# Top-k attention: rescheduling the ScalarE guess statistics for the first tile of each pair across loop trips, with matching prologue and tail counts

A Trainium2 kernel in raw Bass, reviewed for correctness before it was run.

## The reference

~~~python
import numpy as np
import jax
import jax.numpy as jnp
def _softmax(x, axis=-1):
    return jax.nn.softmax(x, axis=axis)
def _gelu(x):
    return jax.nn.gelu(x, approximate=True)
def _silu(x):
    return jax.nn.silu(x)
def _sigmoid(x):
    return jax.nn.sigmoid(x)
def _layernorm(x, axis=-1, eps=1e-05):
    m = jnp.mean(x, axis=axis, keepdims=True)
    v = jnp.var(x, axis=axis, keepdims=True)
    return (x - m) / jnp.sqrt(v + eps)
def _scatter_add(tgt, idx, src, axis=0):
    return tgt.at[idx].add(src)
def _segment_sum(src, seg, n):
    return jax.ops.segment_sum(src, seg, n)
kernel_name = 'mk_conv_seq_d2_conv_nchw512_r2_3fd8e4'
def setup_inputs(seed: int=0):
    np.random.seed(seed)
    _w = jnp.asarray
    def _rec_inputs():
        import jax
        import jax.numpy as jnp
        _gk = jax.random.key(seed)
        x = -0.0006537 + 1.001 * jax.random.normal(jax.random.fold_in(_gk, 1), (2, 256, 48, 48), jnp.float32)
        return x
    x = _rec_inputs()
    def _L0_conv_setup():
        import jax, jax.numpy as jnp
        import numpy as np
        HEADS = 8
        DHEAD = 32
        TOPK = 64
        EPS = 1e-05
        def _conv1x1(x, Wm, b):
            return jnp.einsum('bchw,oc->bohw', x, Wm) + b[None, :, None, None]
        def _batchnorm(y, g, b):
            m = y.mean(axis=(0, 2, 3), keepdims=True)
            v = y.var(axis=(0, 2, 3), keepdims=True)
            return (y - m) * jax.lax.rsqrt(v + EPS) * g[None, :, None, None] + b[None, :, None, None]
        def _forward(x, Wq, bq, Wk, bk, Wv, bv, Wo, bo, W1, b1, g1, be1, W2, b2, g2, be2):
            B, C, H, W = x.shape
            N = H * W
            def heads(y):
                return y.reshape(B, HEADS, DHEAD, N).transpose(0, 1, 3, 2)
            q = heads(_conv1x1(x, Wq, bq))
            k = heads(_conv1x1(x, Wk, bk))
            v = heads(_conv1x1(x, Wv, bv))
            scores = jnp.einsum('bhnd,bhmd->bhnm', q, k) * DHEAD ** (-0.5)
            kth = jax.lax.top_k(scores, TOPK)[0][..., -1:]
            masked = jnp.where(scores >= kth, scores, jnp.finfo(scores.dtype).min)
            attn = jax.nn.softmax(masked, axis=-1)
            o = jnp.einsum('bhnm,bhmd->bhnd', attn, v)
            o = o.transpose(0, 1, 3, 2).reshape(B, C, H, W)
            o = _conv1x1(o, Wo, bo) + x
            h1 = jax.nn.relu(_batchnorm(_conv1x1(o, W1, b1), g1, be1))
            h2 = _batchnorm(_conv1x1(h1, W2, b2), g2, be2)
            return h2 + o
        key = jax.random.key(seed)
        ks = jax.random.split(key, 20)
        B, C, H, W = (2, 256, 48, 48)
        MLP = 1024
        def w(k, shape, fan_in):
            return (jax.random.normal(k, shape, jnp.float32) / np.sqrt(fan_in)).astype(jnp.float32)
        x = jax.random.normal(ks[0], (B, C, H, W), jnp.float32)
        return {'x': x, 'Wq': w(ks[1], (C, C), C), 'bq': jnp.zeros((C,), jnp.float32), 'Wk': w(ks[2], (C, C), C), 'bk': jnp.zeros((C,), jnp.float32), 'Wv': w(ks[3], (C, C), C), 'bv': jnp.zeros((C,), jnp.float32), 'Wo': w(ks[4], (C, C), C), 'bo': jnp.zeros((C,), jnp.float32), 'W1': w(ks[5], (MLP, C), C), 'b1': jnp.zeros((MLP,), jnp.float32), 'g1': jnp.ones((MLP,), jnp.float32), 'be1': jnp.zeros((MLP,), jnp.float32), 'W2': w(ks[6], (C, MLP), MLP), 'b2': jnp.zeros((C,), jnp.float32), 'g2': jnp.ones((C,), jnp.float32), 'be2': jnp.zeros((C,), jnp.float32)}
    _L0_conv_all = _L0_conv_setup()
    _L0_conv_in = {k: v for k, v in _L0_conv_all.items() if k in ('Wq', 'bq', 'Wk', 'bk', 'Wv', 'bv', 'Wo', 'bo', 'W1', 'b1', 'g1', 'be1', 'W2', 'b2', 'g2', 'be2')}
    del _L0_conv_all
    def _L1_conv_setup():
        import jax, jax.numpy as jnp
        import numpy as np
        HEADS = 8
        DIM_HEAD = 32
        key = jax.random.key(seed)
        k1, k2, k3 = jax.random.split(key, 3)
        dim = 256
        hidden = HEADS * DIM_HEAD
        x = jax.random.normal(k1, (2, dim, 48, 48), dtype=jnp.float32)
        g = jnp.ones((1, dim, 1, 1), dtype=jnp.float32)
        w_qkv = jax.random.normal(k2, (hidden * 3, dim), dtype=jnp.float32) * dim ** (-0.5)
        w_out = jax.random.normal(k3, (dim, hidden), dtype=jnp.float32) * hidden ** (-0.5)
        b_out = jnp.zeros((dim,), dtype=jnp.float32)
        return {'x': x, 'g': g, 'w_qkv': w_qkv, 'w_out': w_out, 'b_out': b_out}
    _L1_conv_all = _L1_conv_setup()
    _L1_conv_in = {k: v for k, v in _L1_conv_all.items() if k in ('g', 'w_qkv', 'w_out', 'b_out')}
    del _L1_conv_all
    return {'x': x, 'L0_conv_Wq': _L0_conv_in['Wq'], 'L0_conv_bq': _L0_conv_in['bq'], 'L0_conv_Wk': _L0_conv_in['Wk'], 'L0_conv_bk': _L0_conv_in['bk'], 'L0_conv_Wv': _L0_conv_in['Wv'], 'L0_conv_bv': _L0_conv_in['bv'], 'L0_conv_Wo': _L0_conv_in['Wo'], 'L0_conv_bo': _L0_conv_in['bo'], 'L0_conv_W1': _L0_conv_in['W1'], 'L0_conv_b1': _L0_conv_in['b1'], 'L0_conv_g1': _L0_conv_in['g1'], 'L0_conv_be1': _L0_conv_in['be1'], 'L0_conv_W2': _L0_conv_in['W2'], 'L0_conv_b2': _L0_conv_in['b2'], 'L0_conv_g2': _L0_conv_in['g2'], 'L0_conv_be2': _L0_conv_in['be2'], 'L1_conv_g': _L1_conv_in['g'], 'L1_conv_w_qkv': _L1_conv_in['w_qkv'], 'L1_conv_w_out': _L1_conv_in['w_out'], 'L1_conv_b_out': _L1_conv_in['b_out']}
def reference(x, L0_conv_Wq, L0_conv_bq, L0_conv_Wk, L0_conv_bk, L0_conv_Wv, L0_conv_bv, L0_conv_Wo, L0_conv_bo, L0_conv_W1, L0_conv_b1, L0_conv_g1, L0_conv_be1, L0_conv_W2, L0_conv_b2, L0_conv_g2, L0_conv_be2, L1_conv_g, L1_conv_w_qkv, L1_conv_w_out, L1_conv_b_out):
    import jax
    import jax.numpy as jnp
    def _L0_conv_ref(x, Wq, bq, Wk, bk, Wv, bv, Wo, bo, W1, b1, g1, be1, W2, b2, g2, be2):
        import jax, jax.numpy as jnp
        import numpy as np
        HEADS = 8
        DHEAD = 32
        TOPK = 64
        EPS = 1e-05
        def _conv1x1(x, Wm, b):
            return jnp.einsum('bchw,oc->bohw', x, Wm) + b[None, :, None, None]
        def _batchnorm(y, g, b):
            m = y.mean(axis=(0, 2, 3), keepdims=True)
            v = y.var(axis=(0, 2, 3), keepdims=True)
            return (y - m) * jax.lax.rsqrt(v + EPS) * g[None, :, None, None] + b[None, :, None, None]
        def _forward(x, Wq, bq, Wk, bk, Wv, bv, Wo, bo, W1, b1, g1, be1, W2, b2, g2, be2):
            B, C, H, W = x.shape
            N = H * W
            def heads(y):
                return y.reshape(B, HEADS, DHEAD, N).transpose(0, 1, 3, 2)
            q = heads(_conv1x1(x, Wq, bq))
            k = heads(_conv1x1(x, Wk, bk))
            v = heads(_conv1x1(x, Wv, bv))
            scores = jnp.einsum('bhnd,bhmd->bhnm', q, k) * DHEAD ** (-0.5)
            kth = jax.lax.top_k(scores, TOPK)[0][..., -1:]
            masked = jnp.where(scores >= kth, scores, jnp.finfo(scores.dtype).min)
            attn = jax.nn.softmax(masked, axis=-1)
            o = jnp.einsum('bhnm,bhmd->bhnd', attn, v)
            o = o.transpose(0, 1, 3, 2).reshape(B, C, H, W)
            o = _conv1x1(o, Wo, bo) + x
            h1 = jax.nn.relu(_batchnorm(_conv1x1(o, W1, b1), g1, be1))
            h2 = _batchnorm(_conv1x1(h1, W2, b2), g2, be2)
            return h2 + o
        return _forward(x, Wq, bq, Wk, bk, Wv, bv, Wo, bo, W1, b1, g1, be1, W2, b2, g2, be2)
    def _L1_conv_ref(x, g, w_qkv, w_out, b_out):
        import jax, jax.numpy as jnp
        import numpy as np
        HEADS = 8
        DIM_HEAD = 32
        b, c, H, W = x.shape
        N = H * W
        scale = DIM_HEAD ** (-0.5)
        l2 = jnp.sqrt(jnp.sum(x * x, axis=1, keepdims=True))
        xn = x / jnp.maximum(l2, 1e-12) * g * float(c) ** 0.5
        qkv = jnp.einsum('oc,bchw->bohw', w_qkv, xn)
        q, k, v = jnp.split(qkv, 3, axis=1)
        rs = lambda t: t.reshape(b, HEADS, DIM_HEAD, N)
        q, k, v = (rs(q) * scale, rs(k), rs(v))
        sim = jnp.einsum('bhdi,bhdj->bhij', q, k)
        attn = jax.nn.softmax(sim, axis=-1)
        out = jnp.einsum('bhij,bhdj->bhdi', attn, v)
        out = out.reshape(b, HEADS * DIM_HEAD, H, W)
        return jnp.einsum('oc,bchw->bohw', w_out, out) + b_out[None, :, None, None] + x
    def _gn(v, G=32, eps=1e-05):
        B_, C_, H_, W_ = v.shape
        g = v.reshape(B_, G, C_ // G, H_, W_)
        m = jnp.mean(g, axis=(2, 3, 4), keepdims=True)
        s = jnp.var(g, axis=(2, 3, 4), keepdims=True)
        return ((g - m) / jnp.sqrt(s + eps)).reshape(v.shape)
    def _ln_c(v, eps=1e-06):
        m = jnp.mean(v, axis=1, keepdims=True)
        s = jnp.var(v, axis=1, keepdims=True)
        return (v - m) / jnp.sqrt(s + eps)
    def _ln_t(v, eps=1e-05):
        m = jnp.mean(v, axis=-1, keepdims=True)
        s = jnp.var(v, axis=-1, keepdims=True)
        return (v - m) / jnp.sqrt(s + eps)
    def _to_tokens(v):
        B_, C_, H_, W_ = v.shape
        return v.reshape(B_, C_, H_ * W_).transpose(0, 2, 1)
    def _from_tokens(t, like):
        B_, C_, H_, W_ = like.shape
        return t.transpose(0, 2, 1).reshape(B_, C_, H_, W_)
    x = _L0_conv_ref(x, L0_conv_Wq, L0_conv_bq, L0_conv_Wk, L0_conv_bk, L0_conv_Wv, L0_conv_bv, L0_conv_Wo, L0_conv_bo, L0_conv_W1, L0_conv_b1, L0_conv_g1, L0_conv_be1, L0_conv_W2, L0_conv_b2, L0_conv_g2, L0_conv_be2)
    x = _L1_conv_ref(x, L1_conv_g, L1_conv_w_qkv, L1_conv_w_out, L1_conv_b_out)
    return x
_drawn_inputs = setup_inputs
def setup_inputs(seed=0):
    import zlib
    import numpy as np
    out = dict(_drawn_inputs(seed))
    spreads = {'L0_conv_bq': (0.0, 0.1),
     'L0_conv_bk': (0.0, 0.1),
     'L0_conv_bv': (0.0, 0.1),
     'L0_conv_bo': (0.0, 0.1),
     'L0_conv_b1': (0.0, 0.1),
     'L0_conv_g1': (1.0, 0.2),
     'L0_conv_be1': (0.0, 0.1),
     'L0_conv_b2': (0.0, 0.1),
     'L0_conv_g2': (1.0, 0.2),
     'L0_conv_be2': (0.0, 0.1),
     'L1_conv_g': (1.0, 0.2),
     'L1_conv_b_out': (0.0, 0.1)}
    factors = {}
    for name, (base, spread) in spreads.items():
        noise = np.random.default_rng([zlib.crc32(name.encode()), seed]).standard_normal(out[name].shape)
        drawn = base * np.exp(spread * noise) if base else spread * noise
        out[name] = jnp.asarray(drawn.astype(out[name].dtype))
    for name, factor in factors.items():
        out[name] = (out[name] * factor).astype(out[name].dtype)
    return out
~~~

## The kernel before

This version passed the check below.

Parts that the change does not touch are left out, as marked.

~~~python
from contextlib import ExitStack
import numpy as np
import concourse.bass as bass
from concourse import mybir
F32 = mybir.dt.float32
F32R = mybir.dt.float32r
I32 = mybir.dt.int32
ALU = mybir.AluOpType
ACT = mybir.ActivationFunctionType
AX = mybir.AxisListType
P = 128
B, C, N = 2, 256, 48 * 48
KC = C // P
HEADS, D = 8, 32
MLP = 1024
MT = MLP // P
TOPK = 64
BN_EPS = 1e-5
SCALE = float(D) ** -0.5
BANK = 512
PAIR = 2 * P
PAIRS = N // PAIR
MCH = N // P
ALL_PAIRS = B * HEADS * PAIRS
CHUNK = 36
CHUNKS = N // CHUNK
KEEP = 3
REST = 8
ROUNDS = TOPK // 8
WINDOW = 24
FIRST_GUESS = 0.5326
AIM, STEP = 52, 0.0026
LOWEST = -3.0e38
STEEP = 2.0 ** 60
SCOLS = [(c, min(BANK, N - c)) for c in range(0, N, BANK)]
TGROUPS = [(m, min(4, MCH - m)) for m in range(0, MCH, 4)]
NTG = len(TGROUPS)
# ... lines 38 to 41 left out
def wait_alone(engine, semaphore, value):
    engine.wait_ge(semaphore, value)
    engine.sem_inc(Tally.semaphore, 1)
def constants(nc, ctx):
    sb = lambda name, shape, dt=F32: ctx.enter_context(nc.sbuf_tensor(name, shape, dt))
# ... lines 47 to 51 left out
    made = ctx.enter_context(nc.semaphore("constants_made"))
    Tally.semaphore = ctx.enter_context(nc.semaphore("waits_alone"))
# ... lines 54 to 69 left out
X_PIECES = [(0, 0, BANK), (0, BANK, N), (1, 0, N)]
# ... lines 71 to 76 left out
AHEAD_Q = 3
class Operands:
    def __init__(self, nc, ctx, layer):
        sb = lambda name, shape: ctx.enter_context(nc.sbuf_tensor(layer + name, shape, F32R))
        sem = lambda name: ctx.enter_context(nc.semaphore(layer + name))
# ... lines 82 to 85 left out
HEAD_TILES = B * MCH
# ... lines 87 to 99 left out
def project_heads(nc, xs, w, w_loaded, operands, q_parts, k_parts, v_all, x=None, weights=None, biases=None):
    CW = BANK
    NCH = B * N // CW
    ctx = ExitStack()
    with ctx:
        layer = "p0_" if biases else "p1_"
        sb = lambda name, shape, dt=F32: ctx.enter_context(nc.sbuf_tensor(layer + name, shape, dt))
        sem = lambda name: ctx.enter_context(nc.semaphore(layer + name))
        SLOTS = 4
        high = [sb(f"high{n}", [P, CW], F32R) for n in range(SLOTS)]
        rest = [sb(f"rest{n}", [P, CW], F32R) for n in range(SLOTS)]
        ps = [ctx.enter_context(nc.psum_tensor(f"{layer}ps{n}", [P, BANK], F32)) for n in range(SLOTS)]
        ps_v = [ctx.enter_context(nc.psum_tensor(f"{layer}ps_v{n}", [P, C], F32)) for n in range(2)]
# ... lines 113 to 121 left out
        FIRST_PIECES = 2 * KC * -(-N // CW)
        FIRST_LOADS_AFTER = FIRST_PIECES + 2 * SLOTS - 1
# ... lines 124 to 202 left out
def attention_top(nc, cst, operands, q_parts, k_parts, v_all, o_all, sums):
    ctx = ExitStack()
    with ctx:
        sb = lambda name, shape, dt=F32: ctx.enter_context(nc.sbuf_tensor("a_" + name, shape, dt))
        sem = lambda name: ctx.enter_context(nc.semaphore("a_" + name))
# ... lines 208 to 231 left out
        ps_s = ctx.enter_context(nc.psum_tensor("a_ps_s", [P, 5 * BANK], F32))
        ps_t = [ctx.enter_context(nc.psum_tensor(f"a_ps_t{n}", [P, BANK], F32)) for n in range(2)]
        ps_o = ctx.enter_context(nc.psum_tensor("a_ps_o", [P, BANK], F32))
        O_COL, FLAG_COL = PAIR, PAIR + 2 * D
        v_ready = sem("v_ready")
        buffers_set = sem("buffers_set")
        scores_done, scores_kept = sem("scores_done"), sem("scores_kept")
        tops_taken, dve_order = sem("tops_taken"), sem("dve_order")
        first_guessed, balance_ready = sem("first_guessed"), sem("balance_ready")
        doubt_ready, doubt_counted, any_ready = sem("doubt_ready"), sem("doubt_counted"), sem("any_ready")
# ... lines 242 to 245 left out
        HEAD_PAIRS = B * PAIRS
# ... lines 247 to 267 left out
        def _(pe):
            pe.sem_inc(parts_ready, 1)
            pe.sem_inc(o_kept, 1)
            def score(s, h, tile, first=False):
                ahead, s = divmod(s, HEAD_TILES)
                b, pair = s // MCH, s // 2
                if s % 2 == 0:
                    pe.wait_ge(q_loaded[pair % AHEAD_Q],
                               (h + ahead) * (32 * HEAD_PAIRS // AHEAD_Q) + 32 * (pair // AHEAD_Q + 1))
                if s % MCH == 0:
                    pe.wait_ge(k_loaded[b], (h + ahead) * 64 + 64)
                if not first:
                    pe.wait_ge(scores_kept, tile)
                for c, n in SCOLS:
                    last = pe.matmul(ps_s[:, c:c + n], q_ring[pair % AHEAD_Q][:, P * (s % 2):P * (s % 2) + P],
                                     k_stack[b][:, c:c + n], start=True, stop=True)
                last.then_inc(scores_done, 1)
            def turn(s, g, tile):
                if s % 2 == 1 or g >= 2:
                    pe.wait_ge(turned_kept, tile * NTG + g - 1)
                m0, n = TGROUPS[g]
                for m in range(n):
                    last = pe.transpose(ps_t[(NTG * s + g) % 2][:, P * m:P * m + P],
                                        probs[s % 2][:, P * (m0 + m):P * (m0 + m) + P], cst["ident"][:, :])
                last.then_inc(turned, 1)
            def weigh(s, g, tile):
                pe.wait_ge(turned_kept, tile * NTG + g + 1)
                m0, n = TGROUPS[g]
                for m in range(m0, m0 + n):
                    rows = slice(D * (m % 4), D * (m % 4) + D)
                    last = pe.matmul(ps_o[rows, P * (s % 2):P * (s % 2) + P], v_s[s // MCH][:, m, :], probs_t[:, m, :],
                                     start=m < 4, stop=m + 4 >= MCH)
                if g == NTG - 1:
                    last.then_inc(weighed, 1)
            def count_doubts(pair):
                pe.wait_ge(doubt_ready, pair + 1)
                pe.matmul(ps_o[0:1, FLAG_COL:FLAG_COL + 2], cst["ones"][:, 0:1], doubt[:, :], start=True, stop=True)
                for u in range(2):
                    last = pe.matmul(ps_o[0:1, FLAG_COL + 2:FLAG_COL + 3], cst["ones"][:, 0:1], doubt[:, u:u + 1],
                                     start=u == 0, stop=u == 1)
                last.then_inc(doubt_counted, 1)
            def add_quadrants(pair):
                pe.wait_ge(parts_ready, pair + 2)
                pe.wait_ge(o_kept, pair + 1)
                for u in range(2):
                    last = pe.matmul(ps_o[:, O_COL + D * u:O_COL + D * u + D], parts[:, P * u:P * u + P],
                                     cst["add_up"][:, :], start=True, stop=True)
                last.then_inc(added, 1)
            score(0, 0, 0, first=True)
            for s in range(1, 5):
                score(s, 0, s)
            count_doubts(0)
            with pe.Fori(0, HEADS) as h:
                for p in range(HEAD_PAIRS):
                    pair, tile = h * HEAD_PAIRS + p, h * HEAD_TILES + 2 * p
                    s = 2 * p
                    pe.wait_ge(probs_ready, tile + 1)
                    turn(s, 0, tile)
                    turn(s, 1, tile)
                    score(s + 5, h, tile + 5)
                    if p % PAIRS == 0:
                        pe.wait_ge(v_ready, h * B + p // PAIRS + 1)
                    pe.wait_ge(parts_ready, pair + 1)
                    weigh(s, 0, tile)
                    turn(s, 2, tile)
                    turn(s, 3, tile)
                    weigh(s, 1, tile)
                    turn(s, 4, tile)
                    weigh(s, 2, tile)
                    weigh(s, 3, tile)
                    pe.wait_ge(probs_ready, tile + 2)
                    turn(s + 1, 0, tile + 1)
                    weigh(s, 4, tile)
                    count_doubts(pair + 1)
                    turn(s + 1, 1, tile + 1)
                    turn(s + 1, 2, tile + 1)
                    weigh(s + 1, 0, tile + 1)
                    turn(s + 1, 3, tile + 1)
                    weigh(s + 1, 1, tile + 1)
                    turn(s + 1, 4, tile + 1)
                    for g in range(2, NTG):
                        weigh(s + 1, g, tile + 1)
                    add_quadrants(pair)
                    score(s + 6, h, tile + 6)
        @block.scalar
        def _(act):
            def keep_scores(s, tile):
                act.wait_ge(scores_done, tile + 1)
                act.activation(scores_all[:, s % 4, :], ps_s[:, 0:N], ACT.Copy).then_inc(scores_kept, 1)
            def exponentials(s, h, tile, parity):
                act.wait_ge(masked_ready, tile + 1)
                act.activation(probs[s % 2][:, :], probs[s % 2][:, :], ACT.Exp, scale=SCALE,
                               bias=minus_max[parity][:, s % 2:s % 2 + 1], accum_out=sums[:, s, cols(h, 1)]
                               ).then_inc(probs_ready, 1)
            def keep_turned(s, g, tile):
                m0, n = TGROUPS[g]
                act.wait_ge(turned, tile * NTG + g + 1)
                act.activation(probs_t[:, m0:m0 + n, :],
                               ps_t[(NTG * s + g) % 2][:, 0:n * P].rearrange("p (m q) -> p m q", q=P),
                               ACT.Copy).then_inc(turned_kept, 1)
            def penalty(u, parity):
                act.activation(probs[u][:, :], scores_all[:, 2 * parity + u, :], ACT.Relu, scale=-STEEP,
                               bias=steep_kth[parity][:, u:u + 1]).then_inc(penalty_ready, 1)
            def keep_any(pair):
                act.wait_ge(doubt_counted, pair + 1)
                act.activation(any_doubt[:, :].bitcast(F32), ps_o[0:1, FLAG_COL:FLAG_COL + 3],
                               ACT.Copy).then_inc(any_ready, 1)
            def guess_place(u, pair, parity):
                act.wait_ge(tops_taken, 2 * pair + u + 1)
                act.activation(weighted[:, u, :, :], top8[parity][:, u, 0:CHUNKS, 0:2], ACT.Identity,
                               scale=-FIRST_GUESS / CHUNKS, accum_out=minus_first[:, u:u + 1]).then_inc(first_guessed, 1)
                act.wait_ge(first_guessed, 2 * pair + u + 1)
                act.activation(compared[:, u, :, :], top8[parity][:, u, 0:CHUNKS, 0:KEEP], ACT.Sign,
                               bias=minus_first[:, u:u + 1], accum_out=balance[:, u:u + 1]).then_inc(balance_ready, 1)
            def finish(s, h, pair):
                act.wait_ge(added, pair + 1)
                act.activation(o_all[:, s:s + 2, cols(h * D, D)],
                               ps_o[:, O_COL:O_COL + 2 * D].rearrange("p (u d) -> p u d", d=D),
                               ACT.Copy).then_inc(o_kept, 1)
            for s in range(4):
                keep_scores(s, s)
            for u in range(2):
                guess_place(u, 0, 0)
            keep_any(0)
            act.wait_ge(kth_ready, 1)
            for u in range(2):
                penalty(u, 0)
            with act.Fori(0, HEADS) as h:
                for p in range(HEAD_PAIRS):
                    pair, tile, s, parity = h * HEAD_PAIRS + p, h * HEAD_TILES + 2 * p, 2 * p, p % 2
                    guess_place(0, pair + 1, 1 - parity)
                    exponentials(s, h, tile, parity)
                    keep_scores(s + 4, tile + 4)
                    guess_place(1, pair + 1, 1 - parity)
                    keep_turned(s, 0, tile)
                    keep_turned(s, 1, tile)
                    exponentials(s + 1, h, tile + 1, parity)
                    keep_turned(s, 2, tile)
                    keep_turned(s, 3, tile)
                    keep_turned(s, 4, tile)
                    keep_scores(s + 5, tile + 5)
                    keep_any(pair + 1)
                    keep_turned(s + 1, 0, tile + 1)
                    keep_turned(s + 1, 1, tile + 1)
                    act.wait_ge(kth_ready, pair + 2)
                    penalty(0, 1 - parity)
                    keep_turned(s + 1, 2, tile + 1)
                    keep_turned(s + 1, 3, tile + 1)
                    keep_turned(s + 1, 4, tile + 1)
                    penalty(1, 1 - parity)
                    act.wait_ge(weighed, tile + MCH + 3)
                    act.activation(parts[:, :], ps_o[:, 0:PAIR], ACT.Copy).then_inc(parts_ready, 1)
                    finish(s, h, pair)
        @block.gpsimd
        def _(pool):
            pool.sem_inc(weighed, MCH + 1)
            with pool.Fori(0, HEADS) as h:
                for p in range(HEAD_PAIRS):
                    tile = h * HEAD_TILES + 2 * p
                    if p % PAIRS == 0:
                        b = p // PAIRS
                        wait_alone(pool, weighed, h * HEAD_TILES + b * MCH + 1)
                        pool.tensor_copy(v_s[b][:, :, :],
                                         v_all[:, b * MCH:b * MCH + MCH, cols(h * D, D)]).then_inc(v_ready, 1)
                    for u in range(2):
                        pool.wait_ge(penalty_ready, tile + u + 1)
                        pool.tensor_tensor(probs[u][:, :], scores_all[:, 2 * (p % 2) + u, :], probs[u][:, :],
                                           ALU.subtract).then_inc(masked_ready, 1)
        @block.vector
        def _(dve):
            at = {"n": 0}
            def counted(instruction):
                at["n"] += 1
                instruction.then_inc(dve_order, 1)
                return at["n"]
            after = lambda n: dve.wait_ge(dve_order, n)
            def chunk_tops(tile, s, between=lambda c: None):
                wait_alone(dve, scores_kept, tile + 1)
                for c in range(CHUNKS):
                    last = dve.max(top8[s // 2 % 2][:, s % 2, c, :], scores_all[:, s % 4, CHUNK * c:CHUNK * c + CHUNK])
                    if c < CHUNKS - 1:
                        between(c)
                last.then_inc(tops_taken, 1)
            def prepare(pair, tops):
                wait_alone(dve, tops_taken, 2 * pair + 1)
                counted(dve.max(tops[:, 0, CHUNKS:CHUNKS + REST, 0], tops[:, 0, 0:CHUNKS, KEEP:8]))
                wait_alone(dve, tops_taken, 2 * pair + 2)
                counted(dve.max(tops[:, 1, CHUNKS:CHUNKS + REST, 0], tops[:, 1, 0:CHUNKS, KEEP:8]))
                counted(dve.tensor_reduce(extremes[:, :, :], tops[:, :, 0:CHUNKS, 0:8:7].rearrange("p u c k -> p u k c"),
                                          AX.X, ALU.max))
            def select(pair, tops):
                candidates = lambda u: tops[:, u, :, 0:KEEP]
                below_of = lambda u: below[:, u, :].rearrange("p (c k) -> p c k", k=KEEP)
                after(at["n"])
                dve.wait_ge(balance_ready, 2 * pair + 2)
                factors = counted(dve.tensor_scalar(factor[:, :], balance[:, :], -STEP / 2,
                                                    -(1.0 + STEP * (CHUNKS * KEEP / 2 - AIM)), ALU.mult, ALU.add))
                after(factors)
                guesses = counted(dve.tensor_tensor(guess[:, :], factor[:, :], minus_first[:, :], ALU.mult))
                after(guesses)
                written = [0, 0]
                for u in range(2):
                    rows = counted(dve.tensor_scalar(below_of(u), candidates(u), guess[:, u:u + 1], None, ALU.is_ge,
                                                     ALU.add, accum_out=above_guess[:, u:u + 1]))
                counted(dve.tensor_tensor(beyond[:, :], extremes[:, :, 1], tops[:, :, CHUNKS + REST - 1, 0], ALU.max))
                after(rows)
                for u in range(2):
                    written[u] = counted(dve.scalar_tensor_tensor(below_of(u), candidates(u), guess[:, u:u + 1],
                                                                  candidates(u), ALU.is_lt, ALU.mult))
                counted(dve.tensor_scalar(place[:, :], above_guess[:, :], -1.0, TOPK - 1.0, ALU.mult, ALU.add))
                for r in range(WINDOW // 8):
                    found = [0, 0]
                    for u in range(2):
                        after(written[u])
                        found[u] = counted(dve.max(best[:, u, 8 * r:8 * r + 8], below[:, u, :]))
                    if r < WINDOW // 8 - 1:
                        for u in range(2):
                            after(found[u])
                            written[u] = counted(dve.match_replace(below[:, u, :], best[:, u, 8 * r:8 * r + 8],
                                                                   below[:, u, :], LOWEST))
                for u in range(2):
                    after(found[u])
                    picked_u = counted(dve.scalar_tensor_tensor(picked[:, u, :], places[:, :], place[:, u:u + 1],
                                                                best[:, u, :], ALU.is_equal, ALU.mult,
                                                                accum_out=kth[:, u:u + 1]))
                after(picked_u)
                dve.scalar_tensor_tensor(doubt[:, :], beyond[:, :], 0.0, kth[:, :], ALU.max,
                                         ALU.is_ge).then_inc(doubt_ready, 1)
            def any_of(stage):
                if stage == 0:
                    return dve.transpose(flag_t[:, :], flag[:, :])
                if stage == 1:
                    for q in range(4):
                        last = dve.tensor_copy(flags[:, D * q:D * q + D], flag_t[D * q:D * q + 1, :])
                    return last
                return dve.tensor_reduce(any_above[:, :], flags[:, :], AX.X, ALU.max)
            def count_again(parity, u):
                dve.tensor_scalar(bound[:, :], kth[:, cols(u, 1)], 0.0, LOWEST, ALU.is_le, ALU.mult)
                dve.drain()
                dve.tensor_tensor(bound[:, :], bound[:, :], kth[:, cols(u, 1)], ALU.add)
                dve.drain()
                dve.tensor_scalar(scratch[:, :], scores_all[:, cols(u + 2 * parity, 1), :], bound[:, 0:1], None,
                                  ALU.is_gt, ALU.add, accum_out=above[:, :])
                dve.drain()
                dve.tensor_scalar(flag[:, 0:1], above[:, :], TOPK - 0.5, None, ALU.is_gt)
                for stage in range(3):
                    dve.drain()
                    any_of(stage)
                dve.drain()
            def rounds_again(parity, u):
                dve.tensor_copy(scratch[:, :], scores_all[:, cols(u + 2 * parity, 1), :])
                with dve.Fori(0, ROUNDS) as r:
                    dve.drain()
                    dve.max(eight[:, :], scratch[:, :])
                    dve.drain()
                    dve.match_replace(scratch[:, :], eight[:, :], scratch[:, :], LOWEST)
                dve.drain()
                dve.tensor_copy(kth[:, cols(u, 1)], eight[:, 7:8])
                dve.drain()
            def hand_on(pair, parity):
                after(at["n"])
                dve.sem_clear(dve_order)
                at["n"] = 0
                wait_alone(dve, any_ready, pair + 1)
                doubtful = dve.value_load(any_doubt[0:1, 2:3], min_val=0, max_val=0x44000000)
                with dve.If(doubtful > 0):
                    with dve.Fori(0, 2) as u:
                        doubtful_u = dve.value_load(any_doubt[0:1, cols(u, 1)], min_val=0, max_val=0x44000000)
                        with dve.If(doubtful_u > 0):
                            count_again(parity, u)
                            again = dve.value_load(any_above[0:1, 0:1], min_val=0, max_val=1)
                            with dve.If(again > 0):
                                rounds_again(parity, u)
                    dve.drain()
                dve.tensor_scalar(steep_kth[parity][:, :], kth[:, :], STEEP, None, ALU.mult)
                dve.tensor_scalar(minus_max[parity][:, :], extremes[:, :, 0], -SCALE, None,
                                  ALU.mult).then_inc(kth_ready, 1)
            dve.memset(flag[:, :], 0.0)
            for n in range(2):
                dve.memset(top8[n][:, :, CHUNKS:CHUNKS + REST, 1:KEEP], LOWEST)
            for n in range(WINDOW):
                last = dve.memset(places[:, n:n + 1], float(n))
            last.then_inc(buffers_set, 1)
            dve.wait_ge(buffers_set, 1)
            def pair_step(pair, tile, p, before=True):
                def between(c):
                    if c == 7 and before:
                        select(pair - 1, top8[(p - 1) % 2])
                    if c == 19 and before:
                        hand_on(pair - 1, (p - 1) % 2)
                chunk_tops(tile, 2 * p, between)
                chunk_tops(tile + 1, 2 * p + 1)
                prepare(pair, top8[p % 2])
            for p in range(2):
                pair_step(p, 2 * p, p, before=p > 0)
            with dve.Fori(0, HEADS - 1) as h:
                for p in range(2, HEAD_PAIRS + 2):
                    pair_step(h * HEAD_PAIRS + p, h * HEAD_TILES + 2 * p, p)
            for p in range(2, HEAD_PAIRS):
                pair_step((HEADS - 1) * HEAD_PAIRS + p, (HEADS - 1) * HEAD_TILES + 2 * p, p)
            select(ALL_PAIRS - 1, top8[1])
            dve.wait_ge(doubt_ready, ALL_PAIRS)
            dve.sem_inc(tops_taken, 2)
            hand_on(ALL_PAIRS - 1, 1)
            dve.wait_ge(any_ready, ALL_PAIRS)
            dve.sem_inc(doubt_ready, 1)
            dve.wait_ge(penalty_ready, 2 * ALL_PAIRS)
            dve.sem_inc(kth_ready, 1)
def project_out(nc, cst, xs, o_all, sums, x, w_o, b_o, mlp_weights, next_sources):
    CW = BANK
    NCH = B * N // CW
    ctx = ExitStack()
    with ctx:
        sb = lambda name, shape, dt=F32: ctx.enter_context(nc.sbuf_tensor("r_" + name, shape, dt))
        sem = lambda name: ctx.enter_context(nc.semaphore("r_" + name))
        w, bias = sb("w", [P, KC, C]), sb("bias", [P, KC])
        one_by_sum = sb("one_by_sum", [P, B * MCH, HEADS])
        a = [sb(f"a{n}", [P, KC, CW]) for n in range(2)]
        ps_t = [ctx.enter_context(nc.psum_tensor(f"r_ps_t{n}", [P, CW], F32)) for n in range(4)]
        ps = [ctx.enter_context(nc.psum_tensor(f"r_ps{n}", [P, CW], F32)) for n in range(4)]
        w_loaded, x_loaded = sem("w_loaded"), [sem(f"x_loaded{n}") for n in range(len(X_PIECES))]
        turned, a_ready, proj_done, added = sem("turned"), sem("a_ready"), sem("proj_done"), sem("added")
        inverse_ready, divided = sem("inverse_ready"), sem("divided")
        xf = xs[:, :, :, :].rearrange("p k b n -> p k (b n)")
        block = ctx.enter_context(nc.Block())
        @block.sync
        def _(sync):
            sync.dma_start(w[:, :, :], w_o.rearrange("(k p) o -> p k o", p=P)).then_inc(w_loaded, 16)
            sync.dma_start(bias[:, :], b_o).then_inc(w_loaded, 16)
            for n in range(len(X_PIECES)):
                load_x(sync, xs, x, n, x_loaded)
            mlp_weights.load(sync, next_sources)
        @block.tensor
        def _(pe):
            def turn(c):
                pe.wait_ge(divided, c + 1)
                for kc in range(KC):
                    n = KC * c + kc
                    if n >= 4:
                        pe.wait_ge(a_ready, n - 3)
                    for m in range(4):
                        last = pe.transpose(ps_t[n % 4][:, P * m:P * m + P],
                                            o_all[:, 4 * c + m, P * kc:P * kc + P], cst["ident"][:, :])
                    last.then_inc(turned, 1)
            turn(0)
            pe.wait_ge(w_loaded, 32)
            for c in range(NCH):
                if c + 1 < NCH:
                    turn(c + 1)
                pe.wait_ge(a_ready, KC * c + KC)
                for oc in range(KC):
                    n = KC * c + oc
                    if n >= 4:
                        pe.wait_ge(added, n - 3)
                    for kc in range(KC):
                        last = pe.matmul(ps[n % 4][:, :], w[:, kc, P * oc:P * oc + P], a[c % 2][:, kc, :],
                                         start=kc == 0, stop=kc == KC - 1)
                    last.then_inc(proj_done, 1)
        @block.scalar
        def _(act):
            for c in range(NCH):
                if c >= 2:
                    act.wait_ge(proj_done, KC * (c - 1))
                for kc in range(KC):
                    n = KC * c + kc
                    act.wait_ge(turned, n + 1)
                    act.activation(a[c % 2][:, kc, :], ps_t[n % 4][:, :], ACT.Copy).then_inc(a_ready, 1)
        @block.vector
        def _(dve):
            def divide(c):
                o_c = o_all[:, 4 * c:4 * c + 4, :].rearrange("p m (h d) -> p m h d", d=D)
                inverse_c = one_by_sum[:, 4 * c:4 * c + 4, :].unsqueeze(3).to_broadcast([P, 4, HEADS, D])
                dve.tensor_tensor(o_c, o_c, inverse_c, ALU.mult).then_inc(divided, 1)
            dve.reciprocal(one_by_sum[:, :, :], sums[:, :, :]).then_inc(inverse_ready, 1)
            dve.wait_ge(inverse_ready, 1)
            divide(0)
            divide(1)
            dve.wait_ge(w_loaded, 32)
            for c in range(NCH):
                for piece in first_needed(c):
                    dve.wait_ge(x_loaded[piece], 16 * KC)
                for oc in range(KC):
                    n = KC * c + oc
                    dve.wait_ge(proj_done, n + 1)
                    x_c = xf[:, oc, c * CW:c * CW + CW]
                    dve.scalar_tensor_tensor(x_c, ps[n % 4][:, :], bias[:, oc:oc + 1], x_c,
                                             ALU.add, ALU.add).then_inc(added, 1)
                if c + 2 < NCH:
                    divide(c + 2)
class MlpWeights:
    def __init__(self, nc, ctx):
        sb = lambda name, shape: ctx.enter_context(nc.sbuf_tensor("m_" + name, shape, F32))
        sem = lambda name: ctx.enter_context(nc.semaphore("m_" + name))
        self.w = sb("w", [P, KC * MLP])
        self.vec = {n: sb(n, [P, m]) for n, m in (("b_1", MT), ("g_1", MT), ("be_1", MT), ("b_2", KC),
                                                  ("g_2", KC), ("be_2", KC), ("g_rms", KC))}
        self.w1_loaded, self.vec_loaded = sem("w1_loaded"), sem("vec_loaded")
        self.next_loaded = [sem(f"next_loaded{n}") for n in range(3)]
        self.next_w = self.w[:, 0:3 * KC * C].rearrange("p (t k c) -> p t k c", t=3, k=KC)
    def load(self, sync, sources):
        sync.dma_start(self.w[:, :].rearrange("p (k m) -> p k m", k=KC),
                       sources["w_1"].rearrange("(k p) o -> p k o", p=P)).then_inc(self.w1_loaded, 16)
        for name, t in self.vec.items():
            sync.dma_start(t[:, :], sources[name]).then_inc(self.vec_loaded, 16)
    def load_next(self, sync, sources):
        for n, src in enumerate(sources):
            sync.dma_start(self.next_w[:, n, :, :],
                           src.rearrange("(k p) o -> p k o", p=P)).then_inc(self.next_loaded[n], 16)
def mlp(nc, cst, xs, x1, weights, w_2, next_sources):
    CW = BANK
    NCH = B * N // CW
    ctx = ExitStack()
    with ctx:
        sb = lambda name, shape, dt=F32: ctx.enter_context(nc.sbuf_tensor("m_" + name, shape, dt))
        sem = lambda name: ctx.enter_context(nc.semaphore("m_" + name))
        hid = sb("hid", [P, NCH, MT, CW])
        w, vec, w1_loaded, vec_loaded = weights.w, weights.vec, weights.w1_loaded, weights.vec_loaded
        w1_s = w[:, :].rearrange("p (k m) -> p k m", k=KC)
        w2_s = w[:, :].rearrange("p (k c) -> p k c", k=MT)
        norm, g_scaled = sb("norm", [P, B * MCH]), sb("g_scaled", [P, KC])
# ... lines 688 to 691 left out
        ps_o = ctx.enter_context(nc.psum_tensor("m_ps_o", [P, KC, BANK], F32))
        ps_h = [ctx.enter_context(nc.psum_tensor(f"m_ps_h{n}", [P, BANK], F32)) for n in range(4)]
# ... lines 694 to 753 left out
        def _(act):
            act.sem_inc(hid_kept, 4)
            act.sem_inc(y_kept, KC)
            act.wait_ge(vec_loaded, 16 * 7)
            with act.Fori(0, NCH) as c:
# ... lines 759 to 854 left out
def attention_full(nc, cst, operands, q_parts, k_parts, v_all, o_all):
    ctx = ExitStack()
    with ctx:
        sb = lambda name, shape, dt=F32: ctx.enter_context(nc.sbuf_tensor("b_" + name, shape, dt))
        sem = lambda name: ctx.enter_context(nc.semaphore("b_" + name))
# ... lines 860 to 868 left out
        ps_s = ctx.enter_context(nc.psum_tensor("b_ps_s", [P, 5 * BANK], F32))
        ps_t = [ctx.enter_context(nc.psum_tensor(f"b_ps_t{n}", [P, BANK], F32)) for n in range(2)]
        ps_o = ctx.enter_context(nc.psum_tensor("b_ps_o", [P, BANK], F32))
# ... lines 872 to 876 left out
        BY_DVE, BY_ACT = 2, NTG - 2
        HEAD_PAIRS = B * PAIRS
# ... lines 879 to 899 left out
        def _(pool):
            pool.sem_inc(weighed, PAIRS + 1)
            with pool.Fori(0, HEADS) as h:
                for b in range(B):
# ... lines 904 to 907 left out
        def _(pe):
            pe.sem_inc(kept_by_act, BY_ACT)
            pe.sem_inc(o_ready, 1)
            pe.sem_inc(parts_ready, 1)
            def score(s, h, tile, first=False):
                ahead, s = divmod(s, HEAD_TILES)
# ... lines 914 to 1037 left out
def output(nc, cst, o_all, x1, w_out, b_out, out):
    CW = BANK
    NCH = B * N // CW
    ctx = ExitStack()
    with ctx:
        sb = lambda name, shape, dt=F32: ctx.enter_context(nc.sbuf_tensor("o_" + name, shape, dt))
        sem = lambda name: ctx.enter_context(nc.semaphore("o_" + name))
        w, bias = sb("w", [P, KC, C]), sb("bias", [P, KC])
        a, y = [sb(f"a{n}", [P, KC, CW]) for n in range(2)], sb("y", [P, KC, B * N])
        ps_t = [ctx.enter_context(nc.psum_tensor(f"o_ps_t{n}", [P, CW], F32)) for n in range(4)]
        ps = [ctx.enter_context(nc.psum_tensor(f"o_ps{n}", [P, CW], F32)) for n in range(4)]
# ... lines 1049 to 1114 left out
def build(nc, t, out):
    x1 = nc.dram_tensor("x1", [C, B * N], F32).ap()
    q_parts = nc.dram_tensor("q_parts", [2, C, B * N], F32).ap()
    k_parts = nc.dram_tensor("k_parts", [2, C, B * N], F32).ap()
    ctx = ExitStack()
    with ctx:
        cst = constants(nc, ctx)
        xs = ctx.enter_context(nc.sbuf_tensor("xs", [P, KC, B, N], F32))
        mlp_weights = MlpWeights(nc, ctx)
        v_top = xs[:, :, :, :].rearrange("p k b n -> p (k b n)").rearrange("p (m c) -> p m c", c=C)
        with ExitStack() as top:
            operands = Operands(nc, top, "a_")
            with ExitStack() as first:
                x_in = first.enter_context(nc.sbuf_tensor("x_in", [P, KC, B, N], F32))
                w = first.enter_context(nc.sbuf_tensor("w_in", [P, 3, KC, C], F32))
                w_loaded = [first.enter_context(nc.semaphore(f"w_in_loaded{n}")) for n in range(3)]
                project_heads(nc, x_in, w, w_loaded, operands, q_parts, k_parts, v_top, t["x"],
                              (t["w_k0"], t["w_q0"], t["w_v0"]), (t["b_q"], t["b_k"], t["b_v"]))
            o_top = top.enter_context(nc.sbuf_tensor("o_top", [P, B * MCH, C], F32))
            sums = top.enter_context(nc.sbuf_tensor("sums_top", [P, B * MCH, HEADS], F32))
# ... lines 1135 to 1137 left out
        o_all = ctx.enter_context(nc.sbuf_tensor("o_all", [P, B * MCH, C], F32))
        with ExitStack() as full:
            operands = Operands(nc, full, "b_")
            v_all = full.enter_context(nc.sbuf_tensor("v_all", [P, B * MCH, C], F32))
# ... lines 1142 to 1146 left out
def kernel(**inputs):
# ... lines 1148 to 1168 left out
    t = {name: nc.dram_tensor(name, v.shape, F32, kind="ExternalInput").ap() for name, v in arrays.items()}
    out = nc.dram_tensor("out", [B, C, N], F32, kind="ExternalOutput").ap()
# ... lines 1171 to 1174 left out
~~~

## The change

The threshold guess for the first tile of a pair used to open each ScalarE trip, ahead of the exponentials that TensorE waits for. The change runs it at the end of the preceding trip, while ScalarE would otherwise wait for `added`, so that the exponentials start a trip at once. One guess for pair 1 is peeled into the prologue. The closing increment of `tops_taken` grows from 2 to 3 to release the extra guess made by the last trip.

~~~diff
--- before.py
+++ after.py
@@ -387,16 +387,16 @@
             for s in range(4):
                 keep_scores(s, s)
             for u in range(2):
                 guess_place(u, 0, 0)
+            guess_place(0, 1, 1)
             keep_any(0)
             act.wait_ge(kth_ready, 1)
             for u in range(2):
                 penalty(u, 0)
             with act.Fori(0, HEADS) as h:
                 for p in range(HEAD_PAIRS):
                     pair, tile, s, parity = h * HEAD_PAIRS + p, h * HEAD_TILES + 2 * p, 2 * p, p % 2
-                    guess_place(0, pair + 1, 1 - parity)
                     exponentials(s, h, tile, parity)
                     keep_scores(s + 4, tile + 4)
                     guess_place(1, pair + 1, 1 - parity)
                     keep_turned(s, 0, tile)
@@ -416,8 +416,9 @@
                     keep_turned(s + 1, 4, tile + 1)
                     penalty(1, 1 - parity)
                     act.wait_ge(weighed, tile + MCH + 3)
                     act.activation(parts[:, :], ps_o[:, 0:PAIR], ACT.Copy).then_inc(parts_ready, 1)
+                    guess_place(0, pair + 2, parity)
                     finish(s, h, pair)
         @block.gpsimd
         def _(pool):
             pool.sem_inc(weighed, MCH + 1)
@@ -566,9 +567,9 @@
             for p in range(2, HEAD_PAIRS):
                 pair_step((HEADS - 1) * HEAD_PAIRS + p, (HEADS - 1) * HEAD_TILES + 2 * p, p)
             select(ALL_PAIRS - 1, top8[1])
             dve.wait_ge(doubt_ready, ALL_PAIRS)
-            dve.sem_inc(tops_taken, 2)
+            dve.sem_inc(tops_taken, 3)
             hand_on(ALL_PAIRS - 1, 1)
             dve.wait_ge(any_ready, ALL_PAIRS)
             dve.sem_inc(doubt_ready, 1)
             dve.wait_ge(penalty_ready, 2 * ALL_PAIRS)
~~~

## The check

The check is the build for the chip, then a run in the instruction-level simulator with its race detector on. The run must end, and the outputs must be finite and agree with the reference within bounds. The ways it can end:

A. it passes
B. a data race: two accesses to the same memory (SBUF, PSUM or DRAM) that nothing orders, a PSUM bank conflict among them
C. a semaphore race: a wait that different increments can meet, or an increment or clear that is not ordered with a wait and can change what the wait sees
D. deadlock or hang: instructions wait on each other for ever, whether the build finds the cycle, the simulator stops, or the run times out
E. NaN or inf turns up in an output or on the way
F. wrong values: finite, but they differ from the reference by more than the check allows
G. a read of memory that was never written or still holds another tile's data, or an access out of bounds
H. the build refuses the kernel: no space, an operand or instruction that the hardware rules do not allow, or a check of the builder such as low-precision accumulation
I. the chip stops the program with an error

## The review, before the run

**Order of guesses and their counts.** `guess_place` waits for `first_guessed` at `2 * pair + u + 1`, so calls must come in (pair, u) order. The new order is (0,0), (0,1), (1,0) in the prologue. Each trip then does (pair+1, 1) and (pair+2, 0). The sequence is unbroken, so `first_guessed` and `balance_ready` keep their numbering. Safe.

**Tail.** The last trip calls `guess_place(0, ALL_PAIRS + 1, ...)`, which needs `tops_taken` at 2·ALL_PAIRS+3. Real tiles give 2·ALL_PAIRS and `dve.sem_inc(tops_taken, 3)` gives the rest. Safe.

**`balance` and `minus_first`, single buffered.** `select(pair+1)` reads them. `guess_place(0, pair + 2, parity)` overwrites column 0 after `tops_taken` reaches 2·(pair+2)+1. That increment sits on the last `dve.max` of a tile whose chunk 7 already ran `select(pair+1)`, with its `after(factors)` and `after(guesses)` waits. Safe, by the same edge as before.

**`top8`.** The guess for pair+2 reads `top8[parity]`. DVE rewrites that buffer for pair+4, after `keep_scores` of trip pair+2, which ScalarE issues later. `prepare` writes only rows from `CHUNKS` up, outside the rows that are read. Safe.

**PSUM bank `ps_o`.** The guess touches no PSUM. Moving it ahead of `finish` only delays `o_kept`. The later ScalarE accesses keep their own waits. Safe.

**Steady-state progress.** At the end of trip `pair`, ScalarE waits for the first tile of pair+2. DVE needs three things to finish that tile:
- `scores_kept` at 2·pair+5, from `keep_scores(s + 4, tile + 4)`.
- `balance_ready` at 2·pair+4, from `guess_place(1, pair + 1, ...)`.
- `any_ready` at pair+2 for `hand_on(pair+1)`, from `keep_any(pair + 1)`.

All three precede the moved guess within the trip. `act.wait_ge(kth_ready, pair + 2)` has already waited for that `hand_on`. The loop body is live.

**Prologue progress, the place to trust least.** ScalarE now runs `guess_place(0, 0, 0)`, `guess_place(1, 0, 0)`, `guess_place(0, 1, 1)`, then `keep_any(0)`. The third call waits for `tops_taken` ≥ 3.

`tops_taken` is 2 after pair 0. The third increment is on the last of 64 maxima (`CHUNKS` = 2304/36) in `chunk_tops(2, 2, between)`, inside `pair_step(1, 2, 1)`.

That step has `before=True`. After chunk 7 it runs `select(0)`, which can finish because `balance_ready` is 2. After chunk 19 it runs `hand_on(0, 0)`, which executes `wait_alone(dve, any_ready, pair + 1)`, that is `any_ready` ≥ 1. Chunks 20 to 63 come behind that wait on the same engine.

The first `any_ready` increment comes from `keep_any(0)`, which now stands behind the blocked guess on ScalarE. The Trainium skill's page "TensorE: Matmul & The Clock Gate" gives ScalarE and VectorE strict FIFO queues, so neither engine can pass its own wait. The cycle is:
- ScalarE waits for `tops_taken` = 3 and finds 2.
- DVE waits for `any_ready` = 1 and finds 0.
- The increment each needs lies behind the other's wait.

TensorE does not break it. `count_doubts(0)` completes once `doubt_ready` is 1, but only `keep_any(0)` turns that into `any_ready`. TensorE then waits for `probs_ready`, and GpSimd for `penalty_ready`.

An initial increment of `any_ready` in the omitted lines would break the cycle. It is ruled out in practice: `hand_on` reads `any_doubt` by `value_load` under exactly this wait, and one free increment would let it read before `keep_any` wrote.

In the old order `keep_any(0)` came before any wait on `tops_taken` for pair 1. The steady state keeps that rule, while the prologue reverses it. Placing the peeled guess after `keep_any(0)` would restore it.

**Shapes, dtypes, numerics.** Operands and arithmetic are unchanged, so no build refusal or value error is expected. The stall comes before any attention output is produced.

Chances: A 3, B 1, C 1, D 93, E 0, F 1, G 0, H 1, I 0.
Forecast: D.

## The result

The version deadlocked.

~~~text
DeadlockException: Deadlock detected!
simulate(): machine quiescent with 29 timeline(s) still parked — deadlock:
  core 0 I-1062: parked on DeviceAcquire { device: Engine { engine: PE, component: WAIT_STAGE }, role: OTHER, parts: DeviceParts { mask: 65535, mode: 0 } }
  core 0 I-1062: parked on SemWait { wait: SyncWait { sync_type: semaphore, id: 142, ant_name: Some("a_probs_ready"), wait_mode: sem_ge_reg, wait_value: None, wait_reg: Some("PE_tmp_1059") }, receive_overhead_ns: 29 }
  core 0 I-1063: parked on DeviceAcquire { device: Engine { engine: PE, component: WAIT_STAGE }, role: OTHER, parts: DeviceParts { mask: 65535, mode: 0 } }
  core 0 I-1064: parked on DeviceAcquire { device: Engine { engine: PE, component: WAIT_STAGE }, role: OTHER, parts: DeviceParts { mask: 65535, mode: 0 } }
  core 0 I-1065: parked on DeviceAcquire { device: Engine { engine: PE, component: WAIT_STAGE }, role: OTHER, parts: DeviceParts { mask: 65535, mode: 0 } }
  core 0 I-1066: parked on DeviceAcquire { device: Engine { engine: PE, component: WAIT_STAGE }, role: OTHER, parts: DeviceParts { mask: 65535, mode: 0 } }
  core 0 I-1067: parked on DeviceAcquire { device: Engine { engine: PE, component: WAIT_STAGE }, role: OTHER, parts: DeviceParts { mask: 65535, mode: 0 } }
  core 0 I-1068: parked on DeviceAcquire { device: Engine { engine: PE, component: WAIT_STAGE }, role: OTHER, parts: DeviceParts { mask: 65535, mode: 0 } }
  core 0 I-1069: parked on DeviceAcquire { device: Engine { engine: PE, component: WAIT_STAGE }, role: OTHER, parts: DeviceParts { mask: 65535, mode: 0 } }
  core 0 I-22672: parked on SemWait { wait: SyncWait { sync_type: semaphore, id: 130, ant_name: Some("a_scores_done"), wait_mode: sem_ge_reg, wait_value: None, wait_reg: Some("SP_tmp_776") }, receive_overhead_ns: 0 }
  core 0 I-3756: parked on DeviceAcquire { device: Engine { engine: Activation, component: WAIT_STAGE }, role: OTHER, parts: DeviceParts { mask: 65535, mode: 0 } }
  core 0 I-3756: parked on SemWait { wait: SyncWait { sync_type: semaphore, id: 132, ant_name: Some("a_tops_taken"), wait_mode: sem_ge_imm, wait_value: Some(3), wait_reg: None }, receive_overhead_ns: 8 }
  core 0 I-3758: parked on DeviceAcquire { device: Engine { engine: Activation, component: WAIT_STAGE }, role: OTHER, parts: DeviceParts { mask: 65535, mode: 0 } }
  core 0 I-3760: parked on DeviceAcquire { device: Engine { engine: Activation, component: WAIT_STAGE }, role: OTHER, parts: DeviceParts { mask: 65535, mode: 0 } }
[cut]
~~~

## The repair

A later version passed the same check. Against the failing version:

~~~diff
--- before.py
+++ after.py
@@ -382,23 +382,23 @@
             def finish(s, h, pair):
                 act.wait_ge(added, pair + 1)
                 act.activation(o_all[:, s:s + 2, cols(h * D, D)],
                                ps_o[:, O_COL:O_COL + 2 * D].rearrange("p (u d) -> p u d", d=D),
                                ACT.Copy).then_inc(o_kept, 1)
             for s in range(4):
                 keep_scores(s, s)
             for u in range(2):
                 guess_place(u, 0, 0)
-            guess_place(0, 1, 1)
             keep_any(0)
             act.wait_ge(kth_ready, 1)
             for u in range(2):
                 penalty(u, 0)
+            guess_place(0, 1, 1)
             with act.Fori(0, HEADS) as h:
                 for p in range(HEAD_PAIRS):
                     pair, tile, s, parity = h * HEAD_PAIRS + p, h * HEAD_TILES + 2 * p, 2 * p, p % 2
                     exponentials(s, h, tile, parity)
                     keep_scores(s + 4, tile + 4)
                     guess_place(1, pair + 1, 1 - parity)
                     keep_turned(s, 0, tile)
                     keep_turned(s, 1, tile)
                     exponentials(s + 1, h, tile + 1, parity)
~~~

## Which parts matter

Each of these was run through the same check:

- only the part of the repair at lines 391 to 391 (from `guess_place(0, 1, 1)`) of the failing version: deadlocked, as before
- only the part of the repair at lines 396 to 396 (from `with act.Fori(0, HEADS) as h:`) of the failing version: deadlocked, as before

## Why

The fault is one line in the wrong place in the ScalarE prologue: the peeled `guess_place(0, 1, 1)` stands before `keep_any(0)`.

**ScalarE in code order.** It runs four `keep_scores`, then `guess_place(0, 0, 0)`, `guess_place(1, 0, 0)`, `guess_place(0, 1, 1)`, then `keep_any(0)`. The third guess begins with `act.wait_ge(tops_taken, 2 * pair + u + 1)`, which is 2·1 + 0 + 1 = 3. The increment of `any_ready` comes from `keep_any(0)`, after that wait.

**VectorE in code order.** Pair 0 has two tiles, and each adds one to `tops_taken` on its last `dve.max`, so the count is 2. `pair_step(1, 2, 1)` then begins tile 2, the third tile.
- After chunk 7 it runs `select(0)`.
- After chunk 19 it runs `hand_on(0, 0)`, which holds `wait_alone(dve, any_ready, pair + 1)`, a wait for 1.
- Chunks 20 to 63 come after that wait. The increment that makes `tops_taken` 3 is on the last of them.

So ScalarE, with `keep_any(0)` still ahead of it, waits for VectorE's third tile. VectorE, with the end of that tile still ahead of it, waits for `keep_any(0)`. Neither can go on.

**The message.** Instruction I-3756 on Activation is parked on `a_tops_taken`, `wait_value: Some(3)`, which is the value counted for the peeled guess. TensorE is parked on `a_probs_ready`. In its code that wait occurs only inside the head loop, behind `count_doubts(0)`, which needs `doubt_ready` at 1. `select(0)` provides that, so VectorE had got past chunk 7 of tile 2. `probs_ready` comes from `exponentials`, which ScalarE reaches only after its prologue.

**The repair.** It is a move: the call is deleted above `keep_any(0)` and written again after the two `penalty(u, 0)` calls. ScalarE now gives `any_ready` first. VectorE finishes `hand_on(0, 0)`, raises `kth_ready`, and goes through chunks 20 to 63 to make `tops_taken` 3. The guess then finds its count. This cures the cycle; it does not silence the check.

**The partial runs.** Both halves are needed.
- With only the insertion, the early call remains, and with it the same cycle.
- With only the deletion, the guess for the first tile (`u` = 0) of pair 1 is made nowhere. By count, the first trip's `guess_place(1, pair + 1, 1 - parity)` raises `first_guessed` from 2 to 3 and then waits for 2·1 + 1 + 1 = 4, which nothing ahead of it provides. ScalarE stops on its own count. That run's message is not printed, so this is from the code.

The guess at the end of each trip and `dve.sem_inc(tops_taken, 3)` are not part of the cycle. Both stay in the version that passed.

**Not settled.** The printed part of the message is cut before any VectorE entry, so its park on `any_ready` is read from the code. Whether the guess could stand directly after `keep_any(0)`, before the `kth_ready` wait, was not run. By the same order it should also be free of the cycle.

## On a chip

The fault would hang the chip as well, because the cycle is in the semaphore waits of the program and not in a rule of the checker. This rests on the code, and on the Trainium skill's page "Debugging Trainium Hangs", which names an unsatisfiable set of semaphore waits as a cause of hangs; no run on a chip is shown.

## The review in hindsight

The review forecast D, which was the outcome, and named the cycle. The printed message shows its ScalarE half, the wait for 3 on `tops_taken`; the VectorE half and the count of 2 follow from the code. The deciding step was to treat the prologue apart from the loop. It had found the loop body live, since `keep_any(pair + 1)` precedes the moved guess in every trip, and then asked whether the peeled copy kept that order. It followed `before=True` into `between`, saw that `hand_on` runs after chunk 19 of the very tile whose last chunk raises the count, and placed `keep_any(0)` behind the blocked wait.

It also argued against one way out, an initial increment of `any_ready` in lines not printed, by noting that `value_load` reads `any_doubt` under that wait. Its proposed place for the guess, after `keep_any(0)`, agrees with the repair, which puts it there but behind the `penalty` calls as well. No real flaw shows.

## What to carry to other kernels

When work is moved to the end of a loop trip and one copy is peeled into the prologue, check the peeled copy against every call that precedes it in the steady state, not only against the numbering of its semaphores. A wait for the end of a tile on an in-order producer is also a wait for every wait the producer makes in the middle of that tile. Where the waiting engine itself supplies what the producer waits for there, it must supply it earlier in its own order. Counts can be right on every trip and at the tail while the prologue order alone deadlocks.
